# A change to a kernel

A Trainium2 kernel in raw Bass. Each change is traced through the code before it is run; then its result is given, and at the end why.

## The inputs

From the reference program:

~~~python
kernel_name = 'mk_cond_seq_d4_seqx_r4_fd4b12'
~~~

The reference program's inputs, by name, type and shape:

~~~text
x: float32 [8, 512, 256]
cond_256: float32 [8, 64]
L0_cond_attn_gamma_w: float32 [256, 64]
L0_cond_attn_beta_w: float32 [256, 64]
L0_cond_W_q: float32 [256, 256]
L0_cond_W_k: float32 [256, 256]
L0_cond_W_v: float32 [256, 256]
L0_cond_W_o: float32 [256, 256]
L0_cond_attn_alpha_w: float32 [256, 64]
L0_cond_ffn_gamma_w: float32 [256, 64]
L0_cond_ffn_beta_w: float32 [256, 64]
L0_cond_gate_w: float32 [1024, 256]
L0_cond_hidden_w: float32 [1024, 256]
L0_cond_out_w: float32 [256, 1024]
L0_cond_out_b: float32 [256]
L0_cond_ffn_alpha_w: float32 [256, 64]
L1_cond_norm_w: float32 [256, 64]
L1_cond_up_w: float32 [2048, 256]
L1_cond_down_w: float32 [256, 1024]
L2_cond_Wd: float32 [128, 256]
L2_cond_bd: float32 [128]
L2_cond_Wu: float32 [256, 128]
L2_cond_bu: float32 [256]
L2_cond_Wdd: float32 [32768, 64]
L2_cond_bdd: float32 [32768]
L2_cond_Wdu: float32 [32768, 64]
L2_cond_bdu: float32 [32768]
L3_cond_weight: float32 [256]
L3_cond_bias: float32 [256]
L3_cond_lin_w: float32 [256, 64]
L3_cond_lin_b: float32 [256]
~~~

## The kernel

This version passes the check below. Parts that the changes do not touch are left out, as marked.

~~~python
from contextlib import ExitStack
import numpy as np
import concourse.bass as bass
from concourse import mybir
F32 = mybir.dt.float32
F32R = mybir.dt.float32r
BF16 = mybir.dt.bfloat16
ALU = mybir.AluOpType
ACT = mybir.ActivationFunctionType
AX = mybir.AxisListType
P = 128
B, T, D = 8, 512, 256
HEADS, HD = 16, 16
NC = 64
FF = 1024
BN = 128
TT = T // P
KC = D // P
FC = FF // P
G = 4
NG = HEADS // G
STACKED = ((0, 0, 1, 1, 0, 2), (0, 1, 0, 1, 2, 0))
STACK = len(STACKED[0]) * HD
LEAD = 8
SOFTMAX_SCALE = 0.25
RMS_EPS, LN_EPS = 1e-6, 1e-5
DELTA_SCALE = 0.1
ROUND = 1.5 * 2.0 ** 23
HYPER = 2 * BN * D // 2
SLICE = HYPER // B
HN = 256
AG, AB, FG, FB, L1S = range(5)
NV = 5
R_ALPHA_A, R_ALPHA_F, R_ALPHA_F_B, R_L3 = range(4)
NR = 4
END = object()
class Mark:
    def __init__(self, counter, section, at):
        self.counter, self.section, self.at = counter, section, at
class Counter:
    def __init__(self, prog, sem, step):
        self.prog, self.sem, self.step, self.n, self.pre = prog, sem, step, 0, 0
    def mark(self):
        self.n += self.step
        return Mark(self, self.prog.section, self.n)
class Slot:
    def __init__(self, prog, name):
        self.name, self.free = name, []
        prog.slots.append(self)
class Section:
    def __init__(self, trips):
        self.trips, self.items, self.start, self.total, self.left = trips, {}, {}, {}, {}
class Engine:
    def __init__(self, prog, name, sem):
        self.prog, self.name = prog, name
        self.counter = Counter(prog, sem, 1)
        self.carrier = prog.carrier if name in ("pool", "sp") else None
    def __call__(self, fn, after=(), mark=None, carried=False):
        item = [fn, list(after), None, carried]
        self.prog.section.items.setdefault(self.name, []).append(item)
        self.last = item
        if mark is not None:
            item[2] = mark
            return mark.mark()
        return None
    def mark(self):
        if self.last[2] is None:
            self.last[2] = self.counter
            return self.counter.mark()
        return Mark(self.last[2], self.prog.section, self.last[2].n)
    def wait(self, *marks):
        self.prog.section.items.setdefault(self.name, []).append([None, list(marks), None, True])
    def play(self, e):
# ... lines 74 to 114 left out
class Program:
    def __init__(self, nc, ctx):
        self.nc, self.ctx = nc, ctx
        self.slots, self.counters = [], []
        self.carrier = ctx.enter_context(nc.semaphore("carrier"))
        self.sections = [Section(0)]
        self.section = self.sections[0]
    def sem(self, name):
        return self.ctx.enter_context(self.nc.semaphore(name))
    def engine(self, name):
        e = Engine(self, name, self.sem(f"done_{name}"))
        self.counters.append(e.counter)
        return e
    def dma_counter(self, name):
        c = Counter(self, self.sem(f"dma_{name}"), 16)
        self.counters.append(c)
        return c
    def slot(self, name):
        return Slot(self, name)
    def loop(self, trips):
        s = Section(trips)
        s.start = {c: c.n for c in self.counters}
        self.sections.append(s)
        self.section = s
        for slot in self.slots:
            slot.free = [slot.name]
    def end_loop(self):
        s = self.section
        for c in self.counters:
            s.total[c] = c.n - s.start[c]
            c.n = s.start[c] + s.trips * s.total[c]
            c.pre = max(c.pre, s.total[c])
        for slot in self.slots:
            s.left[slot.name] = [m for m in slot.free if isinstance(m, Mark)]
        self.sections.append(Section(0))
        self.section = self.sections[-1]
        for slot in self.slots:
            slot.free = s.left[slot.name]
def weave(*flows):
    live = [[f[0], f[1], f[2] if len(f) > 2 else 10 ** 6] for f in flows]
    while live:
        for f in list(live):
            for _ in range(f[1]):
                if next(f[0], END) is END:
                    f[2] = 0
                    break
            f[2] -= 1
            if f[2] <= 0:
                live.remove(f)
def take(flow, n):
    for _ in range(n):
        next(flow, None)
def run(flow):
    for _ in flow:
        pass
def cond_seq(nc, x, cond_t, vec_t, row_t, wqk_t, wv_t, wo_t, wg_t, wh_t, wout_t, out_b, wup_t, wdown_t,
             hyper, wd_t, bdd_t, wu_t, bdu_t, bd, bu, lin_b, ln_w, ln_b, out):
    with ExitStack() as ctx:
        prog = Program(nc, ctx)
        pe, act, dve, pool, sp = (prog.engine(n) for n in ("pe", "act", "dve", "pool", "sp"))
        def dram(name, shape, dt):
            return nc.dram_tensor(name, shape, dt, kind="Internal").ap()
# ... lines 177 to 180 left out
        def sb(name, shape, dt=F32, on=ctx):
            return on.enter_context(nc.sbuf_tensor(name, shape, dt))
        psum = ctx.enter_context(nc.psum_tensor("psum", [P, 8, 512], F32))
        bank = [prog.slot(f"bank{k}") for k in range(8)]
        def mm(out_, lhs, rhs, start, stop, after=(), **kw):
            pe(lambda e, i: e.matmul(out_, lhs, rhs, start=start, stop=stop, **kw), after)
        def transpose(out_, in_, ident_, after=()):
            pe(lambda e, i: e.transpose(out_, in_, ident_), after)
        def activation(out_, in_, func, after=(), **kw):
            act(lambda e, i: e.activation(out_, in_, func, **kw), after)
            return act.mark()
        def copy(eng, out_, in_, after=()):
            if eng is act:
                return activation(out_, in_, ACT.Copy, after)
            eng(lambda e, i: e.tensor_copy(out_, in_), after)
            return eng.mark()
        def tt(eng, out_, a, b, op, after=()):
            eng(lambda e, i: e.tensor_tensor(out_, a, b, op), after)
            return eng.mark()
        def ts(eng, out_, a, s1, s2, op0, op1, after=()):
            eng(lambda e, i: e.tensor_scalar(out_, a, s1, s2, op0, op1), after)
            return eng.mark()
        def dma(counter, dst, src, after=()):
            def start(e, i):
                return e.dma_start(dst(i) if callable(dst) else dst, src(i) if callable(src) else src)
            return sp(start, after, mark=counter)
        def f32(ap):
            return ap.bitcast(F32)
        def fp32_terms(high, low, w_high, w_low):
            return ((high, w_high), (high, w_low), (low, w_high))
        ident = sb("ident", [P, P])
# ... lines 212 to 237 left out
        QS = sb("QS", [P, HEADS, T], BF16, big)
        KS = sb("KS", [P, HEADS, T], BF16, big)
        Hh = sb("Hh", [P, KC, T], F32R, big)
        Hl = sb("Hl", [P, KC, T], F32R, big)
        H = sb("H", [P, KC * T], F32, big)
        XN = H[:, :].rearrange("p (t d) -> p t d", t=TT)
        XA = sb("XA", [P, TT, D], F32, big)
        X1 = sb("X1", [P, TT, D], F32, big)
        VA = sb("VA", [P, TT, HEADS, 2 * HD], F32, big)
        MR = sb("MR", [3 * G, T], BF16, big)
        NM = sb("NM", [P, NG, TT, G], F32, big)
        NMp = sb("NMp", [P, TT, 3, G], BF16, big)
        NMr = sb("NMr", [P, TT, G], F32, big)
        ss = sb("ss", [P, TT], F32, big)
        rms = sb("rms", [P, 2, TT], F32, big)
        rec = sb("rec", [P, TT, G], F32, big)
        quant = sb("quant", [P, 2, 6], F32, big)
        HW = sb("HW", [P, G * HN], F32, big)
        HO = sb("HO", [P, HN], F32, big)
        def split_pair(name, chunks, n):
            high = sb(name + "_high", [P, chunks, n], F32R, big)
            with ExitStack() as s:
                whole = sb(name + "_whole", [P, chunks, n], F32, s)
            return high, sb(name + "_low", [P, chunks, n], F32R, big), whole
# ... lines 262 to 264 left out
        WGh, WGl, WG = split_pair("WG", KC, FF)
        WHh, WHl, WH = split_pair("WH", KC, FF)
        WOUTh, WOUTl, WOUT = split_pair("WOUT", FC, D)
        WUPh, WUPl, WUP = split_pair("WUP", KC, 2 * FF)
        WDN = sb("WDN", [P, FC, D], BF16, big)
        base = nc.sbuf_base
        with ExitStack() as s:
            PR = sb("PR", [P, 2, G, T], F32, s)
        with ExitStack() as s:
            QT = sb("QT", [P, 2, 3, T], BF16, s)
            QR = sb("QR", [P, T], F32, s)
            Gh = sb("Gh", [P, KC, T], F32R, s)
            Gl = sb("Gl", [P, KC, T], F32R, s)
        with ExitStack() as s:
            sb("hold_queries", [P, 4 * T], F32, s)
            ROWV = sb("ROWV", [P, 4 * D], F32, s)
        with ExitStack() as s:
            HV = sb("HV", [P, 2, FF], F32, s)
            Q16 = sb("Q16", [P, 2, FF], BF16, s)
            QT16 = sb("QT16", [P, 2, FC, P], BF16, s)
        sb("hold_first", [P, 2 * G * T], F32, big)
        with ExitStack() as s:
            OA = sb("OA", [P, 2, T], F32, s)
            ON = sb("ON", [P, TT, D], F32, s)
            OTh = sb("OTh", [P, KC, T], F32R, s)
            OTl = sb("OTl", [P, KC, T], F32R, s)
        with ExitStack() as s:
            TAB = sb("TAB", [P, (NV + 3) * D], F32, s)
            DW = sb("DW", [P, FC * D], F32, s)
        with ExitStack() as s:
            SG = sb("SG", [P, 2, T], F32, s)
            PP = sb("PP", [P, 2, T], F32, s)
# ... lines 297 to 299 left out
        slot = {n: prog.slot(n) for n in
                ("QS", "KS", "H", "Hparts", "Gparts", "QR", "XA", "X1", "VA", "MR", "NMp", "ss", "rms", "rec", "vec", "bc",
                 "HW", "HO", "QT0", "QT1", "PR0", "PR1", "HV0", "HV1", "Q160", "Q161", "QT160", "QT161",
                 "OA0", "OA1", "ON", "OT", "SG0", "SG1", "PP0", "PP1", "PX0", "PX1", "quant0", "quant1",
                 "qk_dram0", "qk_dram1")}
        c_in, c_rowv, c_x, c_res, c_bc, c_hw, c_ho, c_m, c_mid, c_out = (
            prog.dma_counter(n) for n in ("in", "row_vectors", "x", "residual", "rows", "hyper", "hyper_out", "maxima", "mid", "out"))
        c_w = {n: prog.dma_counter("w_" + n) for n in ("qk", "v", "o", "gate", "hidden", "out", "up", "down")}
        c_qk = [prog.dma_counter(f"qk_out{k}") for k in range(2)]
        c_stack = [prog.dma_counter(f"stacks{k}") for k in range(2)]
# ... lines 310 to 314 left out
        slot["XA_ready"] = dma(c_x, XA[:, :, :], x[0].rearrange("(t p) d -> p t d", p=P))
        def load_weights(name, whole, src, queue=sp):
            src = src.rearrange("(c p) n -> p c n", p=P)
            return queue(lambda e, i: e.dma_start(whole, src), mark=c_w[name])
# ... lines 319 to 321 left out
        def split_weights(name, high, low, whole, there, eng=dve):
            h2, l2, w2 = (w[:, :, :].rearrange("p c n -> p (c n)") for w in (high, low, whole))
            m_high = copy(act, h2, w2, [there])
            return tt(eng, l2, w2, f32(h2), ALU.subtract, [m_high])
        for t in range(TT):
            pool(lambda e, i, t=t: e.memset(VA[:, t, :, HD:2 * HD], 1.0))
        va_init = pool.mark()
        dve(lambda e, i: e.memset(KS[STACK:STACK + 3, :, :], 1.0))
# ... lines 330 to 339 left out
        m_v = copy(dve, vecs[:, :, :].rearrange("p v b -> p (v b)"), psum[:, 0, 0:NV * KC * B], [m_vec])
        m_v = ts(dve, vecs[:, L1S * KC:(L1S + 1) * KC, :], vecs[:, L1S * KC:(L1S + 1) * KC, :], 1.0, None,
                 ALU.add, ALU.bypass, [m_v])
        slot["vec"].free = [m_v]
        slot["VA"].free = [va_init]
        bank[0].free = [m_v]
        slot["HO"].free = [m_tab, hyper_ready]
        def norm(src, src_ready, src_reader, gamma, beta, banks, to="H"):
            high, low = {"H": (Hh, Hl), "G": (Gh, Gl)}[to]
            inv = {}
            for th in range(TT // 2):
                for t in (2 * th, 2 * th + 1):
                    free = slot["H"].free if t == 0 else []
                    dve(lambda e, i, t=t: e.tensor_tensor_reduce(
                        out=XN[:, t, :], in0=src[:, t, :], in1=src[:, t, :], scale=1.0, scalar=0.0,
                        op0=ALU.mult, op1=ALU.add, accum_out=ss[:, t:t + 1]), src_ready[t] + free + slot["ss"].free)
                two = slice(2 * th, 2 * th + 2)
                m = ts(pool, rms[:, 0, two], ss[:, two], 1.0 / D, RMS_EPS, ALU.mult, ALU.add,
                       [dve.mark()] + slot["rms"].free)
                inv[th] = tt(pool, rms[:, 1, two], rms[:, 0, two], mhalf[:, two], ALU.pow, [m])
                if th == TT // 2 - 1:
                    slot["ss"].free = [m]
                yield
            for th in range(TT // 2):
                for t in (2 * th, 2 * th + 1):
                    m = ts(dve, XN[:, t, :], src[:, t, :], rms[:, 1, t:t + 1], None, ALU.mult, ALU.bypass, [inv[th]])
                for c in range(KC):
                    for t in (2 * th, 2 * th + 1):
                        transpose(psum[:, banks[c], t * P:(t + 1) * P], XN[:, t, c * P:(c + 1) * P], ident[:, :],
                                  [m] + bank[banks[c]].free)
                up = pe.mark()
                yield
            slot["rms"].free = [m]
            src_reader += [m]
            whole = H[:, :].rearrange("p (c t) -> p c t", c=KC)
            mh, mw = {}, {}
            for ca in range(KC):
                for c, eng in ((ca, act), (KC - 1 - ca, dve)):
                    g = vec[:, gamma * KC + c:gamma * KC + c + 1]
                    b = vec[:, beta * KC + c:beta * KC + c + 1] if beta is not None else None
                    seen = psum[:, banks[c], :]
                    if eng is act:
                        mh[c] = activation(high[:, c, :], seen, ACT.Identity, [up] + slot[to + "parts"].free
                                           + ([mw[c]] if ca else []), scale=g, bias=zero[:, :] if b is None else b)
                    else:
                        mw[c] = ts(dve, whole[:, c, :], seen, g, b, ALU.mult, ALU.bypass if b is None else ALU.add,
                                   [up] + ([mh[c]] if ca else []))
            slot["H_high"] = [mh[c] for c in range(KC)]
            yield
            for c in range(KC):
                bank[banks[c]].free = [mh[c], mw[c]]
                ml = tt(dve, low[:, c, :], whole[:, c, :], f32(high[:, c, :]), ALU.subtract,
                        [mh[c], mw[c]] + slot[to + "parts"].free)
            for t in range(TT):
                slot["H_tile"][t] = [ml]
            yield
            slot["vec_read"] = [mh[KC - 1], mw[0]]
            slot["H"].free = [ml]
        def load_vec(index, after):
            dve(lambda e, i: e.tensor_copy(vec[:, :], vecs[:, :, bass.ds(index(i), 1)].rearrange("p v o -> p (v o)")),
                after)
            return dve.mark()
        def next_batch(i):
            return 0 if i is None else (i + 1) % B
        def load_next():
            slot["XA_ready"] = dma(c_x, XA[:, :, :], lambda i: x[bass.ds(next_batch(i), 1)].rearrange("o (t p) d -> p (o t) d", p=P)
                        if i is not None else x[0].rearrange("(t p) d -> p t d", p=P), slot["XA"].free)
        def norm_next(banks):
            mv = load_vec(next_batch, slot["vec"].free)
            readers = []
            act.wait(mv)
            for _ in norm(XA, [[slot["XA_ready"]]] * TT, readers, AG, AB, banks):
                yield
            slot["XA"].free = readers[-1:]
            slot["H_next"] = slot["H_tile"][TT - 1]
            slot["vec"].free = slot["vec_read"]
        def qk_next(half, banks):
            done = []
            for wq in range(2):
                bk = banks[wq]
                cols = slice((wq * KC + half) * P, (wq * KC + half + 1) * P)
                k = 0
                for kc in range(KC):
                    for w, h in ((WQKh, Hh), (WQKh, Hl), (WQKl, Hh)):
                        mm(psum[:, bk, :], w[:, kc, cols], h[:, kc, :], k == 0, k == 5,
                           slot["H_next"] + bank[bk].free if k == 0 else ())
                        k += 1
                done += [pe.mark()]
                slot["Hparts"].free = done[-1:]
                yield
            for wq in range(2):
                bk = banks[wq]
                qt = slot[f"QT{wq}"]
                m = activation(QT[:, wq, 0, :], psum[:, bk, :], ACT.Copy, done[wq:wq + 1] + qt.free)
                m = tt(dve, QR[:, :], psum[:, bk, :], QT[:, wq, 0, :], ALU.subtract, [m] + slot["QR"].free)
                bank[bk].free = [m]
                m = activation(QT[:, wq, 1, :], QR[:, :], ACT.Copy, [m])
                ml = tt(dve, QT[:, wq, 2, :], QR[:, :], QT[:, wq, 1, :], ALU.subtract, [m])
                slot["QR"].free = [ml]
                w = dma(c_qk[wq], qk_dram[wq, :, half * P:(half + 1) * P, :].rearrange("h p t -> p h t"), QT[:, wq, :, :],
                        [ml] + slot[f"qk_dram{half}"].free)
                qt.free = [w]
                S, name = ((QS, "QS"), (KS, "KS"))[wq]
                for row, part in enumerate(STACKED[wq]):
                    src = qk_dram[wq, part, half * P:(half + 1) * P, :].rearrange("(h r) t -> r h t", r=HD)
                    loaded = dma(c_stack[half], S[row * HD:(row + 1) * HD, 8 * half:8 * half + 8, :], src,
                                 [w] + slot[name].free)
                if wq == 0:
                    yield
            slot[f"qk_dram{half}"].free = [loaded]
            slot[f"stacks{half}"] = [loaded]
            yield
        def v_next(banks):
            for th in range(TT // 2):
                bk = banks[th % 2]
                for t2 in range(2):
                    t = 2 * th + t2
                    k = 0
                    for kc in range(KC):
                        for h, w in fp32_terms(Hh, Hl, WVh, WVl):
                            mm(psum[:, bk, t2 * D:(t2 + 1) * D], h[:, kc, t * P:(t + 1) * P], w[:, kc, :], k == 0, k == 5,
                               slot["H_next"] + bank[bk].free if k == 0 and t2 == 0 else ())
                            k += 1
                m = pe.mark()
                slot["Hparts"].free = [m]
                m2 = copy(act, VA[:, 2 * th:2 * th + 2, :, 0:HD],
                          psum[:, bk, :].rearrange("p (t h d) -> p t h d", t=2, h=HEADS), [m] + slot["VA"].free)
                bank[bk].free = [m2]
                yield
            slot["V_ready"] = [m2]
        started = [False]
        RING = (4, 5, 6)
        ring_at = [0]
        def ring():
            k = RING[ring_at[0] % len(RING)]
            ring_at[0] += 1
            return k
        def maxima(h, t, k, tiles=2):
            free = [m for b in range(tiles) for m in bank[k + b].free]
            for b in range(tiles):
                mm(psum[:, k + b, :], QS[0:STACK, h, (t + b) * P:(t + b + 1) * P], KS[0:STACK, h, :], True, True,
                   ([f"stacks{h // 8}"] if started[0] else slot[f"stacks{h // 8}"]) + free)
            m = pe.mark()
            out_ = NM[:, h // G, t:t + tiles, h % G]
            dve(lambda e, i: e.tensor_reduce(out_, psum[:, k:k + tiles, :], AX.X, ALU.max, negate=True), [m])
            r = dve.mark()
            for b in range(tiles):
                bank[k + b].free = [r]
            slot["nm"] = r
        def maxima_parts(g):
            m = copy(dve, NMp[:, :, 0, :], NM[:, g, :, :], [slot["nm"]] + slot["NMp"].free)
            yield
            m = tt(dve, NMr[:, :, :], NM[:, g, :, :], NMp[:, :, 0, :], ALU.subtract, [m])
            yield
            m = copy(dve, NMp[:, :, 1, :], NMr[:, :, :], [m])
            yield
            slot["parts"] = tt(dve, NMp[:, :, 2, :], NMr[:, :, :], NMp[:, :, 1, :], ALU.subtract, [m])
            yield
        def maxima_rows(g, k):
# ... lines 499 to 510 left out
            slot["MR"].free = slot["mrow"][g]
        def maxima_lead(banks):
            started[0] = False
            parts = iter(())
            for h in range(LEAD):
                for t in range(TT):
                    maxima(h, t, banks[(h * TT + t) % len(banks)], 1)
                    if t < TT - 1 or h % G:
                        next(parts, None)
                    if h >= G and h % G == 1 and t == 1:
                        maxima_rows(h // G - 1, banks[(h * TT + t + 1) % len(banks)])
                    yield
                if h % G == G - 1:
                    parts = maxima_parts(h // G)
            run(parts)
            yield
            maxima_rows(LEAD // G - 1, banks[0])
            yield
        def attention():
            started[0] = True
            slot["mrow"] = {g: [f"mrow{g}"] for g in range(LEAD // G)}
            def products(g, kc, pr, ready):
                for j in range(G):
                    mm(psum[32 * j:32 * j + 32, 7, :], VA[:, kc, G * g + j, :], PR[:, pr, j, :], kc == 0, kc == TT - 1,
                       ready + (bank[7].free if kc == 0 else []) + ["V_ready"], tile_position=(0, 32 * j))
                m = pe.mark()
                slot[f"PR{pr}"].free = [m]
                return m
            def group_out(g, m):
                b = g % 2
                m = copy(act if g < 2 else dve, OA[:, b, :], psum[:, 7, :], [m] + slot[f"OA{b}"].free)
                bank[7].free = [m]
                return m
# ... lines 544 to 558 left out
            def scores(h, kc, pr, j):
                k = ring()
                mm(psum[:, k, :], KS[0:STACK + 3, h, kc * P:(kc + 1) * P], QS[0:STACK + 3, h, :], True, True,
                   [f"stacks{h // 8}"] + slot["mrow"][h // G] + bank[k].free)
                m = pe.mark()
                m = activation(PR[:, pr, j, :], psum[:, k, :], ACT.Exp, [m] + slot[f"PR{pr}"].free, scale=SOFTMAX_SCALE)
                bank[k].free = [m]
                return m
            pend, evac, parts = None, None, None
            for step in range(HEADS):
# ... lines 569 to 573 left out
                if lead < HEADS:
                    maxima(lead, 0, 0)
                scores(G * g + 2, kc, pr, 2)
                if evac is not None:
                    group_norm(*evac, 2)
                    evac = None
                if pend is not None:
                    m = products(*pend)
                    if pend[1] == TT - 1:
                        evac = (pend[0], group_out(pend[0], m))
                done = scores(G * g + 3, kc, pr, 3)
                if parts is not None:
                    maxima_rows(parts, ring())
                    parts = None
                if lead < HEADS:
                    maxima(lead, 2, 2)
                    if lead % G == G - 1:
                        parts = lead // G
                        run(maxima_parts(parts))
                pend = (g, kc, pr, [done])
                yield
            m = products(*pend)
            slot["VA"].free = slot["KS"].free = slot["QS"].free = [m]
            mo = group_out(pend[0], m)
            yield
            slot["ON_ready"] = [group_norm(pend[0], mo, 6)]
            yield
        def attn_out(tb, ob):
            for c in range(KC):
                for t in range(TT):
                    transpose(psum[:, tb[c], t * P:(t + 1) * P], ON[:, t, c * P:(c + 1) * P], ident[:, :],
                              slot["ON_ready"] + bank[tb[c]].free)
                m = pe.mark()
                mh = activation(OTh[:, c, :], psum[:, tb[c], :], ACT.Copy, [m] + slot["OT"].free)
                ml = tt(dve, OTl[:, c, :], psum[:, tb[c], :], f32(OTh[:, c, :]), ALU.subtract, [mh])
                bank[tb[c]].free = [ml]
            slot["ON"].free = [m]
            yield
            for th in range(2):
                bk = ob[th]
                for t2 in range(2):
                    t = 2 * th + t2
                    k = 0
                    for kc in range(KC):
                        for h, w in fp32_terms(OTh, OTl, WOh, WOl):
                            mm(psum[:, bk, t2 * D:(t2 + 1) * D], h[:, kc, t * P:(t + 1) * P], w[:, kc, :], k == 0, k == 5,
                               [ml] + (bank[bk].free if t2 == 0 else []) if k == 0 else ())
                            k += 1
                m = pe.mark()
                yield
                al = bc[:, R_ALPHA_A:R_ALPHA_A + 1, :].broadcast_to([P, 2, D])
                dst = ON[:, 2 * th:2 * th + 2, :]
                m2 = tt(dve, dst, psum[:, bk, :].rearrange("p (t d) -> p t d", t=2), al, ALU.mult,
                        [m] + slot["ON"].free + slot["bc_ready"])
                bank[bk].free = [m2]
                x1 = X1[:, 2 * th:2 * th + 2, :]
                m2 = tt(dve, x1, x1, dst, ALU.add, [m2] + slot["X1_ready"])
                slot["X1_tile"][2 * th] = slot["X1_tile"][2 * th + 1] = [m2]
            slot["OT"].free = [m]
            slot["ON"].free = [m2]
            yield
        def swiglu():
            pend = None
            def out_products(f, b, ready_):
                for t in range(TT):
                    bk = 4 + t // 2
                    k = 0
                    for h, w in fp32_terms(PPh, PPl, WOUTh, WOUTl):
                        mm(psum[:, bk, (t % 2) * D:(t % 2 + 1) * D], h[:, b, t * P:(t + 1) * P], w[:, f, :],
                           f == 0 and k == 0 and t % 2 == 0, f == FC - 1 and k == 2, ready_ + (bank[bk].free if f == 0 else []),
                           skip_group_check=True)
                        k += 1
                    if t % 2:
                        slot[f"PX{b}"].free = [pe.mark()]
                        slot["halves"][t // 2] = pe.mark()
                        yield
            for f in range(FC):
                b = f % 2
                gb, hb = 2 * b, 2 * b + 1
                cols = slice(f * P, (f + 1) * P)
                marks = []
                pair = (((WGh, WGl), gb), ((WHh, WHl), hb))
                for (wh, wl), bk in pair:
                    for kc in range(KC):
                        for w in (wh, wl):
                            mm(psum[:, bk, :], w[:, kc, cols], Gh[:, kc, :], kc == 0 and w is wh, False,
                               slot["H_high"] + bank[bk].free)
                yield
                for (wh, wl), bk in pair:
                    for kc in range(KC):
                        mm(psum[:, bk, :], wh[:, kc, cols], Gl[:, kc, :], False, kc == KC - 1, slot["H_tile"][0])
                    marks.append(pe.mark())
                m = activation(SG[:, b, :], psum[:, gb, :], ACT.Silu, [marks[0]] + slot[f"SG{b}"].free)
                bank[gb].free = [m]
                m = tt(dve, PP[:, b, :], SG[:, b, :], psum[:, hb, :], ALU.mult, [m, marks[1]] + slot[f"PP{b}"].free)
                bank[hb].free = [m]
                slot[f"SG{b}"].free = [m]
                mh = activation(PPh[:, b, :], PP[:, b, :], ACT.Copy, [m] + slot[f"PX{b}"].free)
                yield
                ml = tt(dve, PPl[:, b, :], PP[:, b, :], f32(PPh[:, b, :]), ALU.subtract, [mh])
                slot[f"PP{b}"].free = [ml]
                if pend is not None:
                    yield from out_products(*pend)
                pend = (f, b, [ml])
            slot["Gparts"].free = [marks[1]]
            last = out_products(*pend)
            for th in range(2):
                next(last)
                m = slot["halves"][th]
                al = bc[:, R_ALPHA_F:R_ALPHA_F + 1, :].broadcast_to([P, 2, D])
                dst = PP[:, th, :].rearrange("p (t d) -> p t d", t=2)
                m2 = tt(dve, dst, psum[:, 4 + th, :].rearrange("p (t d) -> p t d", t=2), al, ALU.mult,
                        [m] + slot[f"PP{th}"].free)
                bank[4 + th].free = [m2]
                x1 = X1[:, 2 * th:2 * th + 2, :]
                m2 = tt(dve, x1, x1, dst, ALU.add, [m2] + slot["X1_ready"])
                slot[f"PP{th}"].free = [m2]
                slot["X1_tile"][2 * th] = slot["X1_tile"][2 * th + 1] = [m2]
                yield
            slot["bc"].free = [m2]
            yield
        def geglu():
            pend = None
            def down(t, b, ready_):
                tb = psum[:, 4, :].bitcast(BF16)
                for f in range(FC):
                    transpose(tb[:, f * P:(f + 1) * P], Q16[:, b, f * P:(f + 1) * P], ident16[:, :],
                              ready_ + bank[4].free)
                m = pe.mark()
                slot[f"Q16{b}"].free = [m]
                m = copy(act, QT16[:, b, :, :].rearrange("p f t -> p (f t)"), tb, [m] + slot[f"QT16{b}"].free)
                bank[4].free = [m]
                return m
            def finish(t, b, ready_):
                for f in range(FC):
                    mm(psum[:, 5, 0:D], QT16[:, b, f, :], WDN[:, f, :], f == 0, f == FC - 1, ready_ + bank[5].free)
                m = pe.mark()
                slot[f"QT16{b}"].free = [m]
                dve(lambda e, i: e.scalar_tensor_tensor(out=X1[:, t, :], in0=psum[:, 5, 0:D], scalar=quant[:, b, 2:3],
                                                        in1=X1[:, t, :], op0=ALU.mult, op1=ALU.add), [m])
                m = dve.mark()
                bank[5].free = [m]
                slot[f"quant{b}"].free = [m]
                return m
            pair = 0
            last = older = None
            act.wait(*[m for k in range(2) for m in slot[f"QT{k}"].free])
            for t in range(TT):
                b = t % 2
                for hf in range(2):
                    gb, vb = 2 * (pair % 2), 2 * (pair % 2) + 1
                    pair += 1
                    marks = []
                    tok = slice(t * P, (t + 1) * P)
                    both = [(bk, slice(off + hf * 512, off + hf * 512 + 512)) for bk, off in ((gb, FF), (vb, 0))]
                    for bk, cols in both:
# ... lines 730 to 733 left out
                    for bk, cols in both:
                        for kc in range(KC):
                            mm(psum[:, bk, :], Hl[:, kc, tok], WUPh[:, kc, cols], False, kc == KC - 1, slot["H_tile"][t])
                        marks.append(pe.mark())
                    hv = HV[:, b, hf * 512:(hf + 1) * 512]
                    m = activation(hv, psum[:, gb, :], ACT.Gelu, [marks[0]] + slot[f"HV{b}"].free)
                    bank[gb].free = [m]
                    m = tt(dve, hv, hv, psum[:, vb, :], ALU.mult, [m, marks[1]])
                    bank[vb].free = [m]
                    dve(lambda e, i, b=b, hf=hf, hv=hv: e.tensor_reduce(
                        quant[:, b, 4 + hf:5 + hf], hv, AX.X, ALU.max, apply_absolute_value=True),
                        [m] + slot[f"quant{b}"].free)
                    if t == TT - 1 and hf == 1:
                        activation(spare[:, :], zero[:, :], ACT.Exp)
                    if hf == 0 and older is not None:
                        finish(*older)
                    if hf == 1 and last is not None:
                        older = (*last[0:2], [down(*last)])
                    yield
                hv = HV[:, b, :]
                m = tt(dve, quant[:, b, 0:1], quant[:, b, 4:5], quant[:, b, 5:6], ALU.max, [dve.mark()])
                m = ts(dve, quant[:, b, 1:2], quant[:, b, 0:1], 1e-5, 1.0 / 127.0, ALU.max, ALU.mult, [m])
                ts(dve, quant[:, b, 2:3], quant[:, b, 1:2], down_mean[:, :], None, ALU.mult, ALU.bypass, [m])
                dve(lambda e, i, b=b: e.reciprocal(quant[:, b, 3:4], quant[:, b, 1:2]))
                m = dve.mark()
                m2 = []
                cut = FF // 2 if t == TT - 1 else FF
                if cut < FF:
                    md = ts(dve, hv[:, cut:], hv[:, cut:], quant[:, b, 3:4], ROUND, ALU.mult, ALU.add, [m])
                    m2 = [ts(dve, Q16[:, b, cut:], hv[:, cut:], ROUND, None, ALU.subtract, ALU.bypass,
                             [md] + slot[f"Q16{b}"].free)]
                m = activation(hv[:, 0:cut], hv[:, 0:cut], ACT.Identity, [m], scale=quant[:, b, 3:4], bias=rounds[:, 0:1])
                m = activation(Q16[:, b, 0:cut], hv[:, 0:cut], ACT.Identity, [m] + slot[f"Q16{b}"].free,
                               scale=1.0, bias=rounds[:, 1:2])
                slot[f"HV{b}"].free = [m] + m2
                last = (t, b, [m] + m2)
            slot["Hparts"].free = [marks[1]]
            finish(*older)
            yield
            m = down(*last)
            yield
            m = finish(last[0], last[1], [m])
            there = dma(c_mid, lambda i: mid_dram[bass.ds(i, 1)].rearrange("o p t d -> (o p) t d"), X1[:, :, :], [m])
            slot["X1"].free = [there]
            yield
        def hyper_load(q):
            slot["HW_ready"] = [dma(c_hw, HW[:, :], lambda i: hyper[:, bass.ds(i * SLICE + q * G * HN, G * HN)],
                                    slot["HW"].free)]
        def hyper_slice(bk):
            quarters = SLICE // (G * HN)
            for q in range(quarters):
                for j in range(G):
                    mm(psum[32 * j:32 * j + 32, bk, 0:HN], hyper_lhs[:, :], HW[:, j * HN:(j + 1) * HN], True, True,
                       slot["HW_ready"] + bank[bk].free, tile_position=(0, 32 * j))
                m = pe.mark()
                slot["HW"].free = [m]
                if q + 1 < quarters:
                    hyper_load(q + 1)
                m = copy(act, HO[:, :], psum[:, bk, 0:HN], [m] + slot["HO"].free)
                bank[bk].free = [m]
                for j in range(G):
                    dma(c_ho, lambda i, q=q, j=j: hyper_dram[:, bass.ds(i * SLICE + (q * G + j) * HN, HN)],
                        HO[32 * j:32 * j + 2 * B, :], [m])
                slot["HO"].free = [Mark(c_ho, prog.section, c_ho.n)]
                yield
        slot["H_tile"] = [[] for _ in range(TT)]
        slot["X1_tile"] = [[] for _ in range(TT)]
        slot["mrow"], slot["halves"] = {}, {}
        run(norm_next((0, 1)))
        for name, whole, src in (("o", WO[:, :, :], wo_t), ("gate", WG[:, :, :], wg_t), ("hidden", WH[:, :, :], wh_t),
                                 ("out", WOUT[:, :, :], wout_t), ("up", WUP[:, :, :], wup_t),
                                 ("down", DW[:, :].rearrange("p (c n) -> p c n", c=FC), wdown_t)):
            arrived[name] = load_weights(name, whole, src, pool)
        pe.wait(split_weights("qk", WQKh, WQKl, WQK, arrived["qk"]))
        pe.wait(split_weights("v", WVh, WVl, WV, arrived["v"]))
        run(qk_next(0, (2, 3)))
        run(qk_next(1, (2, 3)))
        run(v_next((4, 5)))
        rowv = ROWV[0:B, :]
        rows = X1[0:B, :, :].rearrange("p t d -> p (t d)")
        copy(dve, rows[:, 0:2 * D], psum[0:B, 6, 0:2 * D], [m_tab, rowv_in])
        tt(dve, rows[:, 2 * D:3 * D], psum[0:B, 6, D:2 * D], rowv[:, 3 * D:4 * D], ALU.mult)
        m_rows = tt(dve, rows[:, 3 * D:4 * D], psum[0:B, 7, 0:D], rowv[:, 0:D], ALU.add)
        bank[6].free = bank[7].free = [m_rows]
        m = activation(rows[:, 3 * D:4 * D], rows[:, 3 * D:4 * D], ACT.Tanh, [m_rows])
        m = tt(dve, rows[:, 3 * D:4 * D], rows[:, 3 * D:4 * D], rowv[:, 2 * D:3 * D], ALU.add, [m])
        m = tt(dve, rows[:, 3 * D:4 * D], rows[:, 3 * D:4 * D], rowv[:, D:2 * D], ALU.mult, [m])
        m = tt(dve, rows[:, 3 * D:4 * D], rows[:, 3 * D:4 * D], rowv[:, 2 * D:3 * D], ALU.add, [m])
        rows_there = dma(c_in, rows_dram, rows, [m])
        slot["X1"].free = [rows_there]
        sp.wait(rows_there)
        lead = maxima_lead(tuple(range(8)))
        pe.wait(ones_there, va_init)
        act.wait(m_rows)
        for name, high, low, whole in (("o", WOh, WOl, WO), ("gate", WGh, WGl, WG), ("hidden", WHh, WHl, WH),
                                       ("out", WOUTh, WOUTl, WOUT), ("up", WUPh, WUPl, WUP)):
            pe.wait(split_weights(name, high, low, whole, arrived[name], dve if name == "o" else pool))
            take(lead, 4)
        dve(lambda e, i: e.tensor_reduce(quant[:, 0, 0:1], DW[:, :], AX.X, ALU.add, apply_absolute_value=True),
            [arrived["down"]])
        m = dve.mark()
        mm(psum[:, 3, 0:1], ones[:, :], quant[:, 0, 0:1], True, True, [m, const] + bank[3].free)
        m = pe.mark()
        m = ts(dve, down_mean[:, :], psum[:, 3, 0:1], 1.0 / (D * FF), 1e-5, ALU.mult, ALU.max, [m])
        bank[3].free = [m]
        dve(lambda e, i: e.reciprocal(quant[:, 0, 1:2], down_mean[:, :]), [m])
        m = dve.mark()
        m = ts(dve, DW[:, :], DW[:, :], quant[:, 0, 1:2], ROUND, ALU.mult, ALU.add, [m])
        m = ts(dve, DW[:, :], DW[:, :], ROUND, 1.0, ALU.subtract, ALU.min, [m])
        signs_ready = ts(dve, WDN[:, :, :].rearrange("p c n -> p (c n)"), DW[:, :], -1.0, None, ALU.max, ALU.bypass, [m])
        pe.wait(signs_ready)
        run(lead)
        prog.loop(B)
        slot["X1_ready"] = [dma(c_res, X1[:, :, :], lambda i: x[bass.ds(i, 1)].rearrange("o (t p) d -> p (o t) d", p=P),
                                slot["X1"].free)]
        load_next()
        slot["bc_ready"] = [dma(c_bc, bc[:, :, :], lambda i: rows_dram[bass.ds(i, 1), 0:3 * D]
                                .rearrange("o (r d) -> o r d", r=3).broadcast_to([P, 3, D]), slot["bc"].free)]
        hyper_load(0)
        attn = attention()
        take(attn, 10)
        weave((attn, 1, 6), (norm_next((0, 1)), 1))
        qk0, qk1, nv, fin, hyp = qk_next(0, (2, 3)), qk_next(1, (2, 3)), v_next((2, 3)), attn_out((0, 1), (4, 5)), hyper_slice(6)
        take(attn, 1)
        activation(spare[:, :], zero[:, :], ACT.Silu)
        take(qk0, 2)
        take(attn, 1)
        take(fin, 1)
        take(qk0, 1)
        take(fin, 1)
        take(qk0, 1)
        take(nv, 1)
        mv = load_vec(lambda i: i, slot["vec"].free)
        act.wait(mv)
        norm2 = norm(X1, slot["X1_tile"], [], FG, FB, (0, 1), "G")
        take(fin, 1)
        take(norm2, 1)
        take(fin, 1)
        take(nv, 1)
        take(norm2, 1)
        take(qk1, 1)
        take(norm2, 2)
        take(qk1, 1)
        take(hyp, 1)
        take(norm2, 2)
        m = tt(pool, X1[:, :, :], X1[:, :, :], bc[:, R_ALPHA_F_B:R_ALPHA_F_B + 1, :].broadcast_to([P, TT, D]), ALU.add,
               slot["rms"].free)
        slot["X1_ready"] = [m]
        ffn, lead = swiglu(), maxima_lead((6, 7))
        take(ffn, 1)
        take(qk1, 1)
        take(ffn, 1)
        run(qk1)
        take(ffn, 4)
        weave((ffn, 1, 4 * FC - 8), (lead, 1, 4 * FC - 8))
        activation(spare[:, :], zero[:, :], ACT.Gelu)
        norm3 = norm(X1, slot["X1_tile"], [], L1S, None, (0, 1))
        take(ffn, 1)
        take(norm3, 1)
        run(ffn)
        take(norm3, 1)
        take(hyp, 1)
        take(norm3, 4)
        l1 = geglu()
        weave((l1, 2, 3), (lead, 1))
        take(l1, 2)
        take(hyp, 1)
        take(l1, 1)
        take(hyp, 1)
        run(l1)
        slot["vec"].free = slot["vec_read"]
        for name in ("stacks0", "stacks1", "V_ready"):
            prog.section.left[name] = slot[name]
        for g in range(LEAD // G):
            prog.section.left[f"mrow{g}"] = slot["mrow"][g]
        prog.end_loop()
        big.close()
        x3 = [sb(f"x3_{k}", [P, TT, D]) for k in range(2)]
        xth = [sb(f"xth{k}", [P, KC, T], F32R) for k in range(2)]
# ... lines 913 to 935 left out
        everything = [Mark(c, prog.sections[0], c.n) for c in prog.counters if c.n]
        for e in (pe, act, dve, pool, sp):
            e.wait(*everything)
        dma(c_in2, wbase[:, 0, :].rearrange("p (c n) -> p c n", c=KC), wd_t.rearrange("(c p) n -> p c n", p=P))
        dma(c_in2, wbase[:, 1, :], wu_t)
# ... lines 941 to 951 left out
            def at(i):
                return 2 * i + k
# ... lines 954 to 1041 left out
        prog.end_loop()
        sp.wait(*[Mark(c, prog.sections[0], c.n) for c in c_y])
        block = ctx.enter_context(nc.Block())
        block.sync(sp.play)
# ... lines 1046 to 1049 left out
def kernel(x, cond_256, L0_cond_attn_gamma_w, L0_cond_attn_beta_w, L0_cond_W_q, L0_cond_W_k, L0_cond_W_v, L0_cond_W_o,
# ... lines 1051 to 1056 left out
    def a(v):
        return np.asarray(v)
    def tr(*ws):
        return np.concatenate([a(w) for w in ws], axis=0).T
# ... lines 1061 to 1090 left out
    for name, v in arrays.items():
        v = np.ascontiguousarray(v)
        ins["in_" + name] = v
        args.append(nc.dram_tensor("in_" + name, v.shape, mybir.dt.from_np(v.dtype), kind="ExternalInput").ap())
    out = nc.dram_tensor("out", (B, T, D), F32, kind="ExternalOutput").ap()
# ... lines 1096 to 1098 left out
~~~

## The check

Each version is built for the chip and then run in the instruction-level simulator with its race detector on. The run must end, and the outputs must be finite and agree with the reference within bounds. A version can fail by a data race, a semaphore race, a deadlock, NaN or inf, wrong values, a read of memory that it has not written, or a refusal by the build. The simulator fills memory that was never written with NaN and refuses most reads of bytes that still belong to an earlier tile.

## Change 1, to the kernel above

~~~diff
--- before.py
+++ after.py
@@ -271,12 +271,11 @@
         with ExitStack() as s:
             PR = sb("PR", [P, 2, G, T], F32, s)
         with ExitStack() as s:
+            Gh = sb("Gh", [P, KC, T], F32R, s)
+            Gl = sb("Gl", [P, KC, T], F32R, s)
             QT = sb("QT", [P, 2, 3, T], BF16, s)
             QR = sb("QR", [P, T], F32, s)
-            Gh = sb("Gh", [P, KC, T], F32R, s)
-            Gl = sb("Gl", [P, KC, T], F32R, s)
         with ExitStack() as s:
-            sb("hold_queries", [P, 4 * T], F32, s)
             ROWV = sb("ROWV", [P, 4 * D], F32, s)
         with ExitStack() as s:
             HV = sb("HV", [P, 2, FF], F32, s)
@@ -360,15 +359,15 @@
                 if th == TT // 2 - 1:
                     slot["ss"].free = [m]
                 yield
-            for th in range(TT // 2):
-                for t in (2 * th, 2 * th + 1):
-                    m = ts(dve, XN[:, t, :], src[:, t, :], rms[:, 1, t:t + 1], None, ALU.mult, ALU.bypass, [inv[th]])
-                for c in range(KC):
-                    for t in (2 * th, 2 * th + 1):
-                        transpose(psum[:, banks[c], t * P:(t + 1) * P], XN[:, t, c * P:(c + 1) * P], ident[:, :],
-                                  [m] + bank[banks[c]].free)
-                up = pe.mark()
-                yield
+            for t in range(TT):
+                m = ts(dve, XN[:, t, :], src[:, t, :], rms[:, 1, t:t + 1], None, ALU.mult, ALU.bypass, [inv[t // 2]])
+            yield
+            for c in range(KC):
+                for t in range(TT):
+                    transpose(psum[:, banks[c], t * P:(t + 1) * P], XN[:, t, c * P:(c + 1) * P], ident[:, :],
+                              [m] + bank[banks[c]].free)
+            up = pe.mark()
+            yield
             slot["rms"].free = [m]
             src_reader += [m]
             whole = H[:, :].rearrange("p (c t) -> p c t", c=KC)
@@ -415,6 +414,7 @@
             slot["vec"].free = slot["vec_read"]
         def qk_next(half, banks):
             done = []
+            slot["QT_out"] = []
             for wq in range(2):
                 bk = banks[wq]
                 cols = slice((wq * KC + half) * P, (wq * KC + half + 1) * P)
@@ -446,12 +446,14 @@
                                  [w] + slot[name].free)
                 if wq == 0:
                     yield
+                slot["QT_out"].append(w)
             slot[f"qk_dram{half}"].free = [loaded]
             slot[f"stacks{half}"] = [loaded]
             yield
         def v_next(banks):
+            done = []
             for th in range(TT // 2):
-                bk = banks[th % 2]
+                bk = banks[th]
                 for t2 in range(2):
                     t = 2 * th + t2
                     k = 0
@@ -460,12 +462,13 @@
                             mm(psum[:, bk, t2 * D:(t2 + 1) * D], h[:, kc, t * P:(t + 1) * P], w[:, kc, :], k == 0, k == 5,
                                slot["H_next"] + bank[bk].free if k == 0 and t2 == 0 else ())
                             k += 1
-                m = pe.mark()
-                slot["Hparts"].free = [m]
+                done += [pe.mark()]
+                slot["Hparts"].free = done[-1:]
+                yield
+            for th in range(TT // 2):
                 m2 = copy(act, VA[:, 2 * th:2 * th + 2, :, 0:HD],
-                          psum[:, bk, :].rearrange("p (t h d) -> p t h d", t=2, h=HEADS), [m] + slot["VA"].free)
-                bank[bk].free = [m2]
-                yield
+                          psum[:, banks[th], :].rearrange("p (t h d) -> p t h d", t=2, h=HEADS), [done[th]] + slot["VA"].free)
+                bank[banks[th]].free = [m2]
             slot["V_ready"] = [m2]
         started = [False]
         RING = (4, 5, 6)
@@ -609,6 +612,7 @@
                 bank[tb[c]].free = [ml]
             slot["ON"].free = [m]
             yield
+            done = []
             for th in range(2):
                 bk = ob[th]
                 for t2 in range(2):
@@ -619,19 +623,21 @@
                             mm(psum[:, bk, t2 * D:(t2 + 1) * D], h[:, kc, t * P:(t + 1) * P], w[:, kc, :], k == 0, k == 5,
                                [ml] + (bank[bk].free if t2 == 0 else []) if k == 0 else ())
                             k += 1
-                m = pe.mark()
-                yield
+                done += [pe.mark()]
+            slot["OT"].free = done[1:]
+            yield
+            for th in range(2):
                 al = bc[:, R_ALPHA_A:R_ALPHA_A + 1, :].broadcast_to([P, 2, D])
                 dst = ON[:, 2 * th:2 * th + 2, :]
-                m2 = tt(dve, dst, psum[:, bk, :].rearrange("p (t d) -> p t d", t=2), al, ALU.mult,
-                        [m] + slot["ON"].free + slot["bc_ready"])
-                bank[bk].free = [m2]
+                m2 = tt(dve, dst, psum[:, ob[th], :].rearrange("p (t d) -> p t d", t=2), al, ALU.mult,
+                        [done[th]] + slot["ON"].free + slot["bc_ready"])
+                bank[ob[th]].free = [m2]
                 x1 = X1[:, 2 * th:2 * th + 2, :]
                 m2 = tt(dve, x1, x1, dst, ALU.add, [m2] + slot["X1_ready"])
                 slot["X1_tile"][2 * th] = slot["X1_tile"][2 * th + 1] = [m2]
-            slot["OT"].free = [m]
-            slot["ON"].free = [m2]
-            yield
+                if th:
+                    slot["ON"].free = [m2]
+                yield
         def swiglu():
             pend = None
             def out_products(f, b, ready_):
@@ -677,8 +683,9 @@
                 pend = (f, b, [ml])
             slot["Gparts"].free = [marks[1]]
             last = out_products(*pend)
+            run(last)
+            yield
             for th in range(2):
-                next(last)
                 m = slot["halves"][th]
                 al = bc[:, R_ALPHA_F:R_ALPHA_F + 1, :].broadcast_to([P, 2, D])
                 dst = PP[:, th, :].rearrange("p (t d) -> p t d", t=2)
@@ -691,7 +698,6 @@
                 slot["X1_tile"][2 * th] = slot["X1_tile"][2 * th + 1] = [m2]
                 yield
             slot["bc"].free = [m2]
-            yield
         def geglu():
             pend = None
             def down(t, b, ready_):
@@ -717,7 +723,6 @@
                 return m
             pair = 0
             last = older = None
-            act.wait(*[m for k in range(2) for m in slot[f"QT{k}"].free])
             for t in range(TT):
                 b = t % 2
                 for hf in range(2):
@@ -757,13 +762,14 @@
                 dve(lambda e, i, b=b: e.reciprocal(quant[:, b, 3:4], quant[:, b, 1:2]))
                 m = dve.mark()
                 m2 = []
+                free = slot[f"Q16{b}"].free + slot["QT_out"]
                 cut = FF // 2 if t == TT - 1 else FF
                 if cut < FF:
                     md = ts(dve, hv[:, cut:], hv[:, cut:], quant[:, b, 3:4], ROUND, ALU.mult, ALU.add, [m])
                     m2 = [ts(dve, Q16[:, b, cut:], hv[:, cut:], ROUND, None, ALU.subtract, ALU.bypass,
-                             [md] + slot[f"Q16{b}"].free)]
+                             [md] + free)]
                 m = activation(hv[:, 0:cut], hv[:, 0:cut], ACT.Identity, [m], scale=quant[:, b, 3:4], bias=rounds[:, 0:1])
-                m = activation(Q16[:, b, 0:cut], hv[:, 0:cut], ACT.Identity, [m] + slot[f"Q16{b}"].free,
+                m = activation(Q16[:, b, 0:cut], hv[:, 0:cut], ACT.Identity, [m] + free,
                                scale=1.0, bias=rounds[:, 1:2])
                 slot[f"HV{b}"].free = [m] + m2
                 last = (t, b, [m] + m2)
@@ -779,9 +785,10 @@
         def hyper_load(q):
             slot["HW_ready"] = [dma(c_hw, HW[:, :], lambda i: hyper[:, bass.ds(i * SLICE + q * G * HN, G * HN)],
                                     slot["HW"].free)]
-        def hyper_slice(bk):
+        def hyper_slice(banks):
             quarters = SLICE // (G * HN)
             for q in range(quarters):
+                bk = banks[q]
                 for j in range(G):
                     mm(psum[32 * j:32 * j + 32, bk, 0:HN], hyper_lhs[:, :], HW[:, j * HN:(j + 1) * HN], True, True,
                        slot["HW_ready"] + bank[bk].free, tile_position=(0, 32 * j))
@@ -852,54 +859,64 @@
         hyper_load(0)
         attn = attention()
         take(attn, 10)
-        weave((attn, 1, 6), (norm_next((0, 1)), 1))
-        qk0, qk1, nv, fin, hyp = qk_next(0, (2, 3)), qk_next(1, (2, 3)), v_next((2, 3)), attn_out((0, 1), (4, 5)), hyper_slice(6)
+        nn = norm_next((0, 1))
+        weave((attn, 1, 6), (nn, 1, 6))
+        run(nn)
+        take(attn, HEADS - LEAD - 6)
+        qk0, qk1, nv = qk_next(0, (2, 3)), qk_next(1, (6, 7)), v_next((7, 6))
+        fin, hyp = attn_out((0, 1), (4, 5)), hyper_slice((4, 6, 2, 6))
+        take(qk0, 1)
         take(attn, 1)
         activation(spare[:, :], zero[:, :], ACT.Silu)
-        take(qk0, 2)
+        take(qk0, 1)
         take(attn, 1)
         take(fin, 1)
-        take(qk0, 1)
+        take(nv, 1)
         take(fin, 1)
-        take(qk0, 1)
-        take(nv, 1)
         mv = load_vec(lambda i: i, slot["vec"].free)
         act.wait(mv)
         norm2 = norm(X1, slot["X1_tile"], [], FG, FB, (0, 1), "G")
         take(fin, 1)
         take(norm2, 1)
         take(fin, 1)
+        take(norm2, 1)
         take(nv, 1)
-        take(norm2, 1)
-        take(qk1, 1)
+        take(hyp, 1)
         take(norm2, 2)
-        take(qk1, 1)
-        take(hyp, 1)
+        run(nv)
         take(norm2, 2)
         m = tt(pool, X1[:, :, :], X1[:, :, :], bc[:, R_ALPHA_F_B:R_ALPHA_F_B + 1, :].broadcast_to([P, TT, D]), ALU.add,
                slot["rms"].free)
         slot["X1_ready"] = [m]
         ffn, lead = swiglu(), maxima_lead((6, 7))
-        take(ffn, 1)
-        take(qk1, 1)
-        take(ffn, 1)
-        run(qk1)
-        take(ffn, 4)
-        weave((ffn, 1, 4 * FC - 8), (lead, 1, 4 * FC - 8))
+        take(qk0, 1)
+        take(ffn, 2)
+        run(qk0)
+        take(ffn, 6)
+        weave((ffn, 1, 4 * FC - 10), (lead, 1, 4 * FC - 10))
         activation(spare[:, :], zero[:, :], ACT.Gelu)
         norm3 = norm(X1, slot["X1_tile"], [], L1S, None, (0, 1))
+        take(hyp, 1)
+        take(ffn, 1)
         take(ffn, 1)
         take(norm3, 1)
         run(ffn)
         take(norm3, 1)
+        take(qk1, 2)
+        take(norm3, 2)
         take(hyp, 1)
-        take(norm3, 4)
+        take(norm3, 2)
         l1 = geglu()
-        weave((l1, 2, 3), (lead, 1))
-        take(l1, 2)
-        take(hyp, 1)
+        take(l1, 1)
+        take(qk1, 1)
+        take(l1, 1)
+        run(qk1)
+        weave((l1, 1, 6), (lead, 1, 6))
         take(l1, 1)
         take(hyp, 1)
+        take(lead, 3)
+        take(l1, 1)
+        run(lead)
         run(l1)
         slot["vec"].free = slot["vec_read"]
         for name in ("stacks0", "stacks1", "V_ready"):
~~~

### Trace

1. Hunks in order.
 - Overlay: `Gh`, `Gl` move ahead of `QT`, `QR`; the `hold_queries` pad goes, so `ROWV` starts at offset 0.
 - `norm`: all four `ts`, a yield, then all eight transposes, a yield.
 - `qk_next`: new list `slot["QT_out"]`.
 - `v_next`: both products first, both `VA` copies last, no yield after them.
 - `attn_out`: both matmul halves, a yield, then two yielding epilogue halves.
 - `swiglu`: `run(last)` and a yield before the two epilogue halves; last yield removed.
 - `geglu`: `act.wait` on the QT frees removed; `Q16` writes wait on `QT_out`.
 - `hyper_slice`: one bank per quarter, (4, 6, 2, 6).
 - Loop body: new order; qk1 and v on banks 6 and 7.

2. Overlay bytes per partition.
 - `PR` is 2·4·512·4 = 16384: pr0 is 0–8192, pr1 is 8192–16384.
 - New: `Gh` 0–4096, `Gl` 4096–8192, `QT` 8192–14336 (6144), `QR` 14336–16384. The total is still 16384.
 - `HV` is 0–8192, `Q16` 8192–12288, `QT16` 12288–16384.
 - So `HV` now shares bytes with `Gh`/`Gl`, and `Q16`/`QT16` with `QT`/`QR`. `hold_first` still covers 2·4·512·4 = 16384.

3. Does `ROWV` at 0–4096 lose its protection? The pad kept it away from the preamble's `QT`/`QR` at 0–8192. Those are now at 8192 and up, and `Gh` is first written in the loop. `PR` is also first written there. The last `rowv` read feeds `rows_there`, `sp.wait(rows_there)` is emitted before the lead's segments, and the lead's final marks feed the loop. `maxima_rows` is partly left out, so the exact hand-over there is not visible; no printed access overlaps `ROWV` early.

4. `Gh`/`Gl` against `PR`: norm2 writes `Gh` on ACT after `[up]`, a PE mark. Its transposes are emitted after the last `products`, and the Trainium skill's TensorE page states that MATMULs start and complete in program order. DVE's `low` write waits on `mh`. Closed.

5. `QT`/`QR` against `PR`: qk0's evacuation waits on `done`, from PE matmuls emitted after attention ended. Attention yields 16 + 2 = 18 times; the body takes 10 + 6 + (16−8−6 = 2) = 18 before qk0, so the later `take(attn, 1)` calls only exhaust it. Its `QS.free`, `KS.free`, `VA.free` and `ON_ready` exist before any consumer is emitted.

6. Removed `act.wait`: it protected `HV` from `QT`. `HV` now overlays `Gh`/`Gl`, whose last readers are swiglu's PE matmuls. Gelu writes `HV` after `marks[0]`, a later PE matmul. That is enough.

7. Is `QT_out` full when the first `Q16` write is emitted?
 - qk1 has four segments; `take(qk1, 2)` emits only matmuls, and its first `next` resets the list.
 - l1 take 1 is t=0, hf=0. `take(qk1, 1)` evacuates wq 0 and yields before its append.
 - l1 take 2 is t=0, hf=1, with `last` None, so no `down`.
 - `run(qk1)` appends w0, evacuates wq 1 and appends w1.
 - l1 take 3, in the weave, resumes into the quantisation of t=0. `free` then holds both marks.
 ACT waits for both DMAs before `Q16[0]`. The DVE half for t=3 also uses `free`.

8. `QT16` at 12288–16384 against `QT` wq 1 and `QR`: its ACT copy waits on PE transposes of a `Q16` written after `QT_out`. The last `QR` read produces `ml`, which w1 waits on. Ordered, through w1.

9. `Hh`/`Hl` lifetime, since qk1 now runs late: its matmuls are emitted after norm3's second segment. norm3 writes `high` only in its fifth, after `slot["Hparts"].free`, which is qk1's last `done`; v was earlier on PE. `H_next` keeps the list from `norm_next`, because later norms replace the entry in `H_tile`. No value is lost.

10. `norm`: yields are 2 + 1 + 1 + 1 + 1 = 6, as before (2 + 2 + 1 + 1). Takes: nn 6 then run; norm2 1+1+2+2; norm3 1+1+2+2. `m` is the t=3 `ts` on DVE, strict FIFO by the PSUM page, so its completion covers t=0..2. `whole` overwrites `XN` after `up`, now after all eight transposes. norm2's first segment needs `X1_tile[0..1]`, set by fin's third; its second follows fin's fourth.

11. `swiglu` yields: f=0 gives 2, f=1..7 give 4 each = 30, then 1 + 2 = 33. Takes: 2 + 6 + 22 = 30, then one (`run(last)`, which fills both `halves`), then one (half 0). norm3's first segment then reads tiles 0 and 1. `run(ffn)` emits half 1 and sets `bc.free`. Counts agree.

12. Banks.
 - qk0 holds 2, 3 until after norm2. Between, fin uses 0, 1, 4, 5, v uses 7, 6, hyp uses 4, norm2 uses 0, 1. `run(qk0)` precedes swiglu's third segment, the first on 2, 3.
 - v: bank 7 carries `group_out`'s free mark; bank 6 was the final `group_norm` argument. That function is left out, so its marks are not visible. `run(nv)` frees both before lead takes (6, 7).
 - qk1 fills 6, 7 after lead pauses at 22 segments and hyp's second quarter has freed 6. Lead resumes only after `run(qk1)`.
 - hyp quarter 3 uses bank 2 after swiglu and before geglu; quarter 4 uses 6 under its free mark.
 Each printed writer takes the bank's `free` list, so no unordered pair remains in view.

13. `v_next` end: no final yield, but `run(nv)` reaches `slot["V_ready"]`. The `VA` copies wait on `VA.free`. Lead needs `stacks0`, set by `run(qk0)` before the weave; `stacks1` is set by `run(qk1)` before `left` is stored.

14. Semaphores: could a `c_qk` wait be met by another transfer? qk1's DMA waits on `ml`, behind the ACT write gated by `qt.free`, qk0's `w`. The next trip's qk0 DMA follows ACT and DVE work after their `QT_out` waits. One transfer per counter is in flight.

15. Deadlock: each new in-trip wait names a mark emitted earlier, and cross-trip waits name the preceding trip's marks. Emission order therefore satisfies every queue. Lead: 22 + 6 + 3 + rest of 34, then run. geglu: 2 + 6 + 1 + 1, then run, for 11. hyp: four takes for four quarters.

16. Weighing: no fault was followed to a failure. The riskiest new access is the `Q16` write over `QT` still being read by qk1's DMA; `[m] + free` with `slot["QT_out"]` holding both marks closes it. Residual doubt lies in `group_norm` and `maxima_rows`, partly left out. The forecast is a pass.

Verdict before the run: it passes the check (chance of passing: 85 in 100).

### Result

The version passed the check.

## Why change 1 passed

A near version failed with a data race:

~~~text
RaceCondition: Single-core race (core 0)
WRITE(Q16) without proper synchronization with prior op READ(QT) that updates dma_qk_out0 to 96, but this WRITE only waited on dma_qk_out0 >= 80. The prior op is SDMA packets on HWDGE queue of SP (qSPDynamicHW) engines 0,1,2,3,4,5,6,7,8,9,10,11,12,13,14,15 (#88 on engine 0).
Prior Instruction I-348 :  SP DMACopy out=[dt.bfloat16@qk_parts_set+65536:[[512, 128], [131072, 3], [1, 512]]] in=[dt.bfloat16@QT_set:[[3072, 128], [512, 3], [1, 512]]] queue=qSPDynamicHW mode=Copy oob_is_err=True cce_op=AluOpType.bypass single_packet=False ant_dge_precooked=True  update:S[dma_qk_out0]+=16
[cut]
~~~

From that version to this one:

~~~diff
--- before.py
+++ after.py
@@ -724,6 +724,4 @@
             pair = 0
             last = older = None
-            for n in ("Q160", "Q161", "QT160", "QT161"):
-                slot[n].free = [slot[n].name, *slot["QT_out"]]
             for t in range(TT):
                 b = t % 2
@@ -765,11 +763,12 @@
                 m = dve.mark()
                 m2 = []
+                free = slot[f"Q16{b}"].free + slot["QT_out"]
                 cut = FF // 2 if t == TT - 1 else FF
                 if cut < FF:
                     md = ts(dve, hv[:, cut:], hv[:, cut:], quant[:, b, 3:4], ROUND, ALU.mult, ALU.add, [m])
                     m2 = [ts(dve, Q16[:, b, cut:], hv[:, cut:], ROUND, None, ALU.subtract, ALU.bypass,
-                             [md] + slot[f"Q16{b}"].free)]
+                             [md] + free)]
                 m = activation(hv[:, 0:cut], hv[:, 0:cut], ACT.Identity, [m], scale=quant[:, b, 3:4], bias=rounds[:, 0:1])
-                m = activation(Q16[:, b, 0:cut], hv[:, 0:cut], ACT.Identity, [m] + slot[f"Q16{b}"].free,
+                m = activation(Q16[:, b, 0:cut], hv[:, 0:cut], ACT.Identity, [m] + free,
                                scale=1.0, bias=rounds[:, 1:2])
                 slot[f"HV{b}"].free = [m] + m2
~~~

The easiest place to break was `Q16`. The new overlay puts it at bytes 8192–12288, over `QT` at 8192–14336, while qk1's evacuation now runs inside geglu, so qk1's outgoing DMAs may still be reading `QT`. The rule, from the code: `free = slot[f"Q16{b}"].free + slot["QT_out"]` takes its marks when that line runs. Its first run is geglu's third segment, after `run(qk1)` has appended both marks.

The near version ran `slot[n].free = [slot[n].name, *slot["QT_out"]]` at geglu's first segment. By then `take(qk1, 2)` had reset the list and emitted only products, so the copy held no mark of this trip's qk1.

The message fits. `QT_set` without offset is wq 0. Offset 65536 is 128·512, so half 1, qk1. At 16 per transfer and two transfers in the preamble, 80 is qk0's and 96 qk1's of one trip: the second if the semaphore starts at 0 and is never cleared, the first if the counter's `pre`, 32 here, is added at the start (`play`, which would show it, is left out). The >= 80 wait likely came through ACT's `qt.free`. The writing instruction is cut off; both `Q16` halves overlap wq 0's bytes, 8192–11264.

`HV` now overlays `Gh`/`Gl`, whose last readers are earlier PE matmuls; `marks[0]` covers them.

On a chip. No chip run of this version is shown, and a pass in the simulator leaves that open.

The trace in hindsight. The forecast was right, and step 7 decided it: it found when each `QT_out` append happens and that the first `Q16` write is emitted after both. Step 3 leaves the hand-over open because `maxima_rows` is partly left out, but the printed code closes it another way: `pe.wait(signs_ready)` is printed, `signs_ready` is a DVE mark later than every `rowv` read, and each first-trip `Exp` into `PR` waits for a PE matmul behind that wait. The byte totals of step 2 and the segment counts of steps 10, 11 and 15 recount correctly. Step 5's 18 attention yields and step 12's bank 6 rest partly on left-out lines of attention and `group_norm`. The pass settles the doubts over `group_norm` and `maxima_rows` for the simulator only.

To carry over. When a change overlays a buffer on one that DMAs still read and interleaves generators, find the segment in which the list of completion marks is read and check that every append has been emitted by then; a copy taken at the generator's first segment can be empty.
